# A change to a kernel

A Trainium2 kernel in raw Bass. Each change is traced through the code before it is run; then its result is given, and at the end why.

## The inputs

From the reference program:

~~~python
kernel_name = 'mk_adj_preln_d1_adj_r2_df2ebb'
_drawn_inputs = setup_inputs
def setup_inputs(seed: int=0):
    np.random.seed(seed)
    _w = jnp.asarray
    def _rec_inputs():
        import jax
        import jax.numpy as jnp
        _gk = jax.random.key(seed)
        x = -0.0001538 + 1 * jax.random.normal(jax.random.fold_in(_gk, 1), (32, 256, 384), jnp.float32)
        _a = jax.random.bernoulli(jax.random.fold_in(_gk, 2), 0.0625, (32, 256, 256))
        _a = jnp.logical_or(_a, jnp.eye(256, dtype=bool))
        adj = _a
        return (x, adj)
    x, adj = _rec_inputs()
    def _L0_gnn_setup():
        import jax, jax.numpy as jnp
        import numpy as np
        B, S, H = (4, 1024, 384)
        NUM_HEADS = 6
        HEAD_SIZE = H // NUM_HEADS
        NEG = -9000000000000000.0
        def _heads(x):
            b, s, _ = x.shape
            return x.reshape(b, s, NUM_HEADS, HEAD_SIZE).transpose(0, 2, 1, 3)
        key = jax.random.key(seed)
        ks = jax.random.split(key, 10)
        seq_inputs = jax.random.normal(ks[0], (B, S, H), dtype=jnp.float32)
        gm = jax.random.randint(ks[1], (B, S, S), 0, 2) > 0
        graph_mask = gm | jnp.eye(S, dtype=bool)[None]
        sc = 1.0 / np.sqrt(H)
        Wq = jax.random.normal(ks[2], (H, H), dtype=jnp.float32) * sc
        bq = jnp.zeros((H,), dtype=jnp.float32)
        Wk = jax.random.normal(ks[3], (H, H), dtype=jnp.float32) * sc
        bk = jnp.zeros((H,), dtype=jnp.float32)
        Wv = jax.random.normal(ks[4], (H, H), dtype=jnp.float32) * sc
        bv = jnp.zeros((H,), dtype=jnp.float32)
        Wf = jax.random.normal(ks[5], (H, H), dtype=jnp.float32) * sc
        bf = jnp.zeros((H,), dtype=jnp.float32)
        return {'seq_inputs': seq_inputs, 'Wq': Wq, 'bq': bq, 'Wk': Wk, 'bk': bk, 'Wv': Wv, 'bv': bv, 'Wf': Wf, 'bf': bf, 'graph_mask': graph_mask}
    _L0_gnn_all = _L0_gnn_setup()
    _L0_gnn_in = {k: v for k, v in _L0_gnn_all.items() if k in ('Wq', 'bq', 'Wk', 'bk', 'Wv', 'bv', 'Wf', 'bf')}
    del _L0_gnn_all
    return {'x': x, 'adj': adj, 'L0_gnn_Wq': _L0_gnn_in['Wq'], 'L0_gnn_bq': _L0_gnn_in['bq'], 'L0_gnn_Wk': _L0_gnn_in['Wk'], 'L0_gnn_bk': _L0_gnn_in['bk'], 'L0_gnn_Wv': _L0_gnn_in['Wv'], 'L0_gnn_bv': _L0_gnn_in['bv'], 'L0_gnn_Wf': _L0_gnn_in['Wf'], 'L0_gnn_bf': _L0_gnn_in['bf']}
def setup_inputs(seed=0):
    import zlib
    import numpy as np
    out = dict(_drawn_inputs(seed))
    spreads = {'L0_gnn_bq': (0.0, 0.8),
     'L0_gnn_bk': (0.0, 0.8),
     'L0_gnn_bv': (0.0, 0.1),
     'L0_gnn_bf': (0.0, 0.1)}
    factors = {}
    for name, (base, spread) in spreads.items():
        noise = np.random.default_rng([zlib.crc32(name.encode()), seed]).standard_normal(out[name].shape)
        drawn = base * np.exp(spread * noise) if base else spread * noise
        out[name] = jnp.asarray(drawn.astype(out[name].dtype))
    for name, factor in factors.items():
        out[name] = (out[name] * factor).astype(out[name].dtype)
    return out
~~~

## The kernel

This version passes the check below.

~~~python
import math
from contextlib import ExitStack
import concourse.bass as bass
from concourse import mybir
F32 = mybir.dt.float32
F16 = mybir.dt.float16
I32 = mybir.dt.int32
ALU = mybir.AluOpType
ACT = mybir.ActivationFunctionType
AX_X = mybir.AxisListType.X
P = 128
HEADS = 6
EPS = 1e-5
NEG = -9000000000000000.0
H_SCALE = 2.0 ** 10
P_SCALE = 2.0 ** 14
P_RAISE = math.log(P_SCALE)
TOP = 2.0 ** 14
LEAST = 2.0 ** -60
LEAST_QK = 2.0 ** -10
W_COL = (0, 1, 4)
EXPONENT = 0x7F800000
WARM_UPS = 22
WARM_UPS_MORE = 14
FAR = 3.0e38
RING = 4
def gnn_attention(nc, x, adj, Wq, bq, Wk, bk, Wv, bv, Wf, bf, out):
    B, S, H = x.shape
    D = H // HEADS
    C = H // P
    QT = S // P
    V1 = D + 1
    UNITS = QT * C
    GROUPS = UNITS // 2
    LAG = 4
    assert D * 2 == P and QT == 2 and C == 3 and B % 2 == 0
    ctx = ExitStack()
    with ctx:
        def sb(name, shape, dt):
            return ctx.enter_context(nc.sbuf_tensor(name, shape, dt))
        def bank(name):
            return ctx.enter_context(nc.psum_tensor(name, [P, 512], F32))
        def sem(name):
            return ctx.enter_context(nc.semaphore(name))
        w_raw = sb("w_raw", [P, 4, C, H], F32)
        w_hi = sb("w_hi", [P, 4, C, H], F16)
        w_lo = sb("w_lo", [P, 4, C, H], F16)
        qk_bias = sb("qk_bias", [P, 2, C], F32)
        qk_bias_s = sb("qk_bias_s", [P, 2, C], F32)
        bv_col = sb("bv_col", [P, C], F32)
        bv_wide = sb("bv_wide", [P, C, P], F32)
        bf_row = sb("bf_row", [1, H], F32)
        ones_row = sb("ones_row", [1, P], F32)
        bf_full = sb("bf_full", [P, H], F32)
        zeros = sb("zeros", [P, P], F32)
        ident = sb("ident", [P, P], F32)
        half = sb("half", [P, QT], F32)
        p_raise = sb("p_raise", [P, 1], F32)
        peak = sb("peak", [P, 6], F32)
        peak_all = sb("peak_all", [P, 6], F32)
        qkv_bound = sb("qkv_bound", [P, 6], F32)
        qkv_scale = sb("qkv_scale", [P, 6], F32)
        qkv_unscale = sb("qkv_unscale", [P, 6], F32)
        f_bound = sb("f_bound", [P, 1], F32)
        f_scale = sb("f_scale", [P, 1], F32)
        f_unscale = sb("f_unscale", [P, 1], F32)
        qkv_ratio = sb("qkv_ratio", [P, 3], F32)
        logit_product = sb("logit_product", [P, 2], F32)
        logit_unscale = sb("logit_unscale", [P, 1], F32)
        mask_scale = sb("mask_scale", [P, 1], F32)
        out_unscale = sb("out_unscale", [P, 1], F32)
        x_in = [sb(f"x_in{p}", [P, QT, H], F32) for p in range(RING)]
        adj_in = [sb(f"adj_in{p}", [P, QT, S], adj.dtype) for p in range(2)]
        residual = [sb(f"residual{p}", [P, QT, H], F32) for p in range(RING)]
        mask = [sb(f"mask{p}", [P, QT, S], F32) for p in range(2)]
        stats = sb("stats", [P, QT, 6], F32)
        mean_var = sb("mean_var", [P, QT, 2], F32)
        var_s = sb("var_s", [P, QT], F32)
        neg_mean = sb("neg_mean", [P, QT], F32)
        rstd = sb("rstd", [P, QT], F32)
        normed = sb("normed", [P, QT, H], F32)
        h_hi = [sb(f"h_hi{p}", [P, C, S], F16) for p in range(2)]
        h_lo = [sb(f"h_lo{p}", [P, C, S], F16) for p in range(2)]
        qk32 = [sb(f"qk32_{j}", [P, 2, S], F32) for j in range(C)]
        split = [[sb(f"split{p}_{j}", [P, 4, S], F16) for j in range(C)] for p in range(2)]
        v_hi = [sb(f"v_hi{p}", [P, QT, HEADS, V1], F16) for p in range(2)]
        v_lo = [sb(f"v_lo{p}", [P, QT, HEADS, D], F16) for p in range(2)]
        logits = [sb(f"logits{u}", [P, 2, S], F32) for u in range(3)]
        least = [sb(f"least{u}", [P, 2], F32) for u in range(3)]
        raised = [sb(f"raised{u}", [P, 2], F32) for u in range(3)]
        probs = [sb(f"probs{u}", [P, 2, S], F32) for u in range(3)]
        p_rows = [sb(f"p_rows{u}", [P, 2, 2, S], F16) for u in range(UNITS)]
        p_cols = [sb(f"p_cols{u}", [P, 2, 2, QT, P], F16) for u in range(UNITS)]
        inv_sum = [sb(f"inv_sum{t}", [P, HEADS], F32) for t in range(QT)]
        context = [sb(f"context{t}", [P, HEADS, D], F32) for t in range(QT)]
        ct_hi = [sb(f"ct_hi{t}", [P, C, P], F16) for t in range(QT)]
        ct_lo = [sb(f"ct_lo{t}", [P, C, P], F16) for t in range(QT)]
        result = [sb(f"result{t}", [P, H], F32) for t in range(QT)]
        score_bank = [bank("scores0"), bank("scores1")]
        peak_bank = bank("peaks")
        ctx_bank = bank("ctx")
        ring = [bank(f"ring{n}") for n in range(4)]
        R_HT = ring[0:2]
        R_QK = [ring[0], ring[3], ring[2]]
        R_V = [ring[3], ring[2]]
        R_CT = [ring[1], ring[0]]
        R_OUT = [ring[1], ring[3]]
        ctx_ps = ctx_bank[:, 0:HEADS * V1].rearrange("p (h d) -> p h d", h=HEADS)
        w_in = [sem(f"w_in{n}") for n in range(4)]
        small_in = sem("small_in")
        x_loaded = [sem(f"x_loaded{p}") for p in range(RING)]
        adj_loaded = [sem(f"adj_loaded{p}") for p in range(2)]
        p_placed = [sem(f"p_placed{u}") for u in range(UNITS)]
        out_stored = [sem(f"out_stored{t}") for t in range(QT)]
        dve_chain = sem("dve_chain")
        pool_const = sem("pool_const")
        peak_ready = sem("peak_ready")
        peaks_spread = sem("peaks_spread")
        peaks_joined = sem("peaks_joined")
        pool_chain = sem("pool_chain")
        scales_ready = sem("scales_ready")
        factors_ready = sem("factors_ready")
        wide_ready = sem("wide_ready")
        table_loaded = sem("table_loaded")
        w_hi_ready = sem("w_hi_ready")
        w_lo_ready = sem("w_lo_ready")
        bias_ps_ready = sem("bias_ps_ready")
        bf_ready = sem("bf_ready")
        ones_ready = sem("ones_ready")
        moments = sem("moments")
        var_ready = sem("var_ready")
        rstd_ready = sem("rstd_ready")
        norm_ready = sem("norm_ready")
        mask_ready = sem("mask_ready")
        residual_ready = sem("residual_ready")
        ht_ready = sem("ht_ready")
        h_hi_ready = sem("h_hi_ready")
        h_lo_ready = sem("h_lo_ready")
        qk_ready = sem("qk_ready")
        qk32_ready = sem("qk32_ready")
        qk_hi_ready = sem("qk_hi_ready")
        qk_lo_ready = sem("qk_lo_ready")
        v_ready = sem("v_ready")
        v_hi_ready = sem("v_hi_ready")
        v_lo_ready = sem("v_lo_ready")
        scores_ready = sem("scores_ready")
        logits_ready = sem("logits_ready")
        probs_ready = sem("probs_ready")
        raised_ready = sem("raised_ready")
        p_hi_ready = sem("p_hi_ready")
        p_lo_ready = sem("p_lo_ready")
        ctx_ready = sem("ctx_ready")
        inv_ready = sem("inv_ready")
        context_ready = sem("context_ready")
        ct_ready = sem("ct_ready")
        ct_hi_ready = sem("ct_hi_ready")
        ct_lo_ready = sem("ct_lo_ready")
        out_ready = sem("out_ready")
        result_ready = sem("result_ready")
        class Batch:
            def __init__(self, k):
                self.k, self.parity, self.slot = k, k % 2, k % RING
            def __add__(self, n):
                return Batch(self.k + n)
            def exists(self):
                return 0 <= self.k < B
            def count(self, per, extra=0):
                return self.k * per + extra
            def dma_count(self, buffers):
                return (self.k // buffers + 1) * 16
        def wait(eng, s, value):
            if value > 0:
                eng.wait_ge(s, value)
        def pair(j):
            return slice(j * P, (j + 1) * P)
        def w_scale(n):
            return f_scale[:, 0:1] if n == 3 else qkv_scale[:, W_COL[n]:W_COL[n] + 1]
        def cycles(cycle):
            for k in range(0, B + 2):
                cycle(Batch(k))
        x_v = x.rearrange("b (t p) h -> b p t h", p=P)
        adj_v = adj.rearrange("b (t p) k -> b p t k", p=P)
        out_v = out.rearrange("b (t p) h -> b t p h", p=P)
        block = ctx.enter_context(nc.Block())
        @block.sync
        def _(sp):
            def load_x(b):
                sp.dma_start(x_in[b.slot][:], x_v[b.k]).then_inc(x_loaded[b.slot], 16)
            def load_adj(b):
                sp.dma_start(adj_in[b.parity][:], adj_v[b.k]).then_inc(adj_loaded[b.parity], 16)
            def store(b, t):
                wait(sp, result_ready, b.count(2, t + 1))
                sp.dma_start(out_v[b.k, t], result[t][:]).then_inc(out_stored[t], 16)
            def transpose_probs(b, u):
                wait(sp, p_lo_ready, b.count(UNITS, u + 1))
                sp.dma_start_transpose(p_cols[u][:].rearrange("p w a s q -> p (w a s) q"),
                                       p_rows[u][:].rearrange("p w a k -> p (w a k)")).then_inc(p_placed[u], 16)
            def load_w(n, W):
                sp.dma_start(w_raw[:, n], W.rearrange("(c p) n -> p c n", p=P)).then_inc(w_in[n], 16)
            load_x(Batch(0))
            load_w(0, Wq)
            load_w(1, Wk)
            load_w(2, Wv)
            load_w(3, Wf)
            load_adj(Batch(0))
            for k in range(1, RING):
                load_x(Batch(k))
            load_adj(Batch(1))
            sp.wait_ge(mask_ready, 2)
            load_adj(Batch(2))
            def cycle(b):
                here, before, front = b.exists(), (b + -1).exists(), (b + 1).exists()
                if before:
                    transpose_probs(b + -1, 4)
                if (b + -2).exists():
                    store(b + -2, 0)
                if before:
                    transpose_probs(b + -1, 5)
                if here:
                    transpose_probs(b, 0)
                if (b + -2).exists():
                    store(b + -2, 1)
                if here and (b + 4).exists():
                    wait(sp, residual_ready, b.count(2, 2))
                    load_x(b + 4)
                if here:
                    transpose_probs(b, 1)
                if here:
                    transpose_probs(b, 2)
                if (b + 3).exists() and front:
                    wait(sp, mask_ready, (b + 1).count(2, 2))
                    load_adj(b + 3)
                if here:
                    transpose_probs(b, 3)
            cycles(cycle)
            for t in range(QT):
                sp.wait_ge(out_stored[t], 16 * (B + 1))
        @block.gpsimd
        def _(pool):
            def normalise(b):
                wait(pool, var_ready, b.count(2, 2))
                pool.tensor_tensor(rstd[:], var_s[:], half[:], ALU.pow).then_inc(rstd_ready, 1)
                pool.wait_ge(rstd_ready, b.count(1, 1))
                wait(pool, ht_ready, b.count(2, 0))
                for t in range(QT):
                    pool.tensor_scalar(normed[:, t], x_in[b.slot][:, t], neg_mean[:, t:t + 1],
                                       rstd[:, t:t + 1], ALU.add, ALU.mult).then_inc(norm_ready, 1)
            def make_mask(b):
                wait(pool, adj_loaded[b.parity], b.dma_count(2))
                wait(pool, logits_ready, (b + -1).count(2 * UNITS, 0))
                for t in range(QT):
                    pool.tensor_scalar(mask[b.parity][:, t], adj_in[b.parity][:, t], -1.0,
                                       mask_scale[:, 0:1], ALU.add, ALU.mult).then_inc(mask_ready, 1)
            def split_lo(b, j):
                wait(pool, qk_hi_ready, b.count(C, j + 1))
                pool.tensor_tensor(split[b.parity][j][:, 0:4:3, :], qk32[j][:], split[b.parity][j][:, 1:3, :],
                                   ALU.subtract).then_inc(qk_lo_ready, 1)
            def add_bias(b):
                wait(pool, x_loaded[b.slot], b.dma_count(RING))
                if (b + -RING).exists():
                    wait(pool, result_ready, (b + -RING).count(2, 2))
                for t in range(QT):
                    pool.tensor_tensor(residual[b.slot][:, t], x_in[b.slot][:, t], bf_full[:],
                                       ALU.add).then_inc(residual_ready, 1)
            def probs_lo(b, u):
                wait(pool, p_hi_ready, b.count(UNITS, u + 1))
                pool.tensor_tensor(p_rows[u][:, 1], probs[u % 3][:], p_rows[u][:, 0],
                                   ALU.subtract).then_inc(p_lo_ready, 1)
            pool.memset(ident[:], 0.0).then_inc(pool_const, 1)
            pool.memset(half[:], -0.5).then_inc(pool_const, 1)
            pool.memset(ones_row[:], 1.0).then_inc(pool_const, 1)
            pool.memset(p_raise[:], P_RAISE).then_inc(pool_const, 1)
            pool.wait_ge(pool_const, 4)
            pool.affine_select(out=ident[:], in_=ident[:], compare_op=ALU.not_equal, fill=1.0, base=0,
                               pattern=[[-1, P]], channel_multiplier=1).then_inc(pool_const, 1)
            normalise(Batch(0))
            def chained(count):
                pool.wait_ge(pool_chain, count)
            pool.wait_ge(small_in, 64)
            pool.wait_ge(scales_ready, 1)
            pool.tensor_tensor(qkv_ratio[:, 0:2], qkv_scale[:, 2:4], qkv_unscale[:, 0:2],
                               ALU.mult).then_inc(pool_chain, 1)
            pool.tensor_tensor(logit_product[:, 0:1], qkv_unscale[:, 2:3], qkv_unscale[:, 3:4],
                               ALU.mult).then_inc(pool_chain, 1)
            pool.tensor_tensor(logit_product[:, 1:2], qkv_scale[:, 2:3], qkv_scale[:, 3:4],
                               ALU.mult).then_inc(pool_chain, 1)
            for n in range(2):
                pool.tensor_scalar(qk_bias_s[:, n], qk_bias[:, n], qkv_scale[:, 2 + n:3 + n], None,
                                   ALU.mult).then_inc(factors_ready, 1)
            chained(3)
            pool.tensor_scalar(qkv_ratio[:, 0:2], qkv_ratio[:, 0:2], 1.0 / H_SCALE, None,
                               ALU.mult).then_inc(factors_ready, 1)
            pool.tensor_scalar(logit_unscale[:], logit_product[:, 0:1], -1.0 / D ** 0.5, None,
                               ALU.mult).then_inc(factors_ready, 1)
            pool.tensor_scalar(mask_scale[:], logit_product[:, 1:2], -NEG * D ** 0.5, None,
                               ALU.mult).then_inc(factors_ready, 1)
            pool.wait_ge(factors_ready, 5)
            make_mask(Batch(0))
            split_lo(Batch(0), 0)
            normalise(Batch(1))
            split_lo(Batch(0), 1)
            split_lo(Batch(0), 2)
            pool.wait_ge(bf_ready, 1)
            add_bias(Batch(0))
            def cycle(b):
                here, before, front = b.exists(), (b + -1).exists(), (b + 1).exists()
                if before:
                    probs_lo(b + -1, 5)
                if (b + 2).exists():
                    normalise(b + 2)
                if here:
                    probs_lo(b, 0)
                if front:
                    make_mask(b + 1)
                if here:
                    probs_lo(b, 1)
                if front:
                    split_lo(b + 1, 0)
                if here:
                    probs_lo(b, 2)
                if front:
                    split_lo(b + 1, 1)
                if here:
                    probs_lo(b, 3)
                if front:
                    add_bias(b + 1)
                if here:
                    probs_lo(b, 4)
                if front:
                    split_lo(b + 1, 2)
            cycles(cycle)
        @block.scalar
        def _(act):
            def exps(b, u):
                wait(act, p_lo_ready, b.count(UNITS, u - 2))
                wait(act, logits_ready, b.count(2 * UNITS, 2 * u + 2))
                act.activation(raised[u % 3][:], least[u % 3][:], ACT.Identity,
                               bias=p_raise[:, 0:1]).then_inc(raised_ready, 1)
                wait(act, raised_ready, b.count(UNITS, u + 1))
                for a in range(2):
                    act.activation(probs[u % 3][:, a], logits[u % 3][:, a], ACT.Exp,
                                   bias=raised[u % 3][:, a:a + 1], scale=-1.0).then_inc(probs_ready, 1)
            def probs_hi(b, u):
                wait(act, probs_ready, b.count(2 * UNITS, 2 * u + 2))
                act.activation(p_rows[u][:, 0], probs[u % 3][:], ACT.Copy).then_inc(p_hi_ready, 1)
            def h_hi_part(b):
                for n, (c0, c1, src) in enumerate(((0, 2, R_HT[0]), (2, 3, R_HT[1]))):
                    wait(act, ht_ready, b.count(2, n + 1))
                    act.activation(h_hi[b.parity][:, c0:c1].rearrange("p c s -> p (c s)"),
                                   src[:, 0:(c1 - c0) * S], ACT.Relu).then_inc(h_hi_ready, 1)
            def qk_full(b, j):
                wait(act, qk_ready, b.count(C, j + 1))
                for n in range(2):
                    act.activation(qk32[j][:, n], R_QK[j][:, n * S:(n + 1) * S], ACT.Identity,
                                   bias=qk_bias_s[:, n, j:j + 1], scale=qkv_ratio[:, n:n + 1])\
                       .then_inc(qk32_ready, 1)
            def v_hi_part(b, t):
                wait(act, v_ready, b.count(2, t + 1))
                act.activation(v_hi[b.parity][:, t, :, 0:D], R_V[t][:, 0:H].rearrange("p (h d) -> p h d", d=D),
                               ACT.Copy, scale=qkv_ratio[:, 2:3]).then_inc(v_hi_ready, 1)
            def context_hi(b, t):
                wait(act, ct_ready, b.count(2, t + 1))
                act.activation(ct_hi[t][:].rearrange("p c q -> p (c q)"), R_CT[t][:, 0:H],
                               ACT.Copy).then_inc(ct_hi_ready, 1)
            def weights_hi(n, cols=slice(0, H)):
                act.activation(w_hi[:, n, :, cols], w_raw[:, n, :, cols], ACT.Copy,
                               scale=w_scale(n)).then_inc(w_hi_ready, 1)
            def load_column(dst, src):
                act.dma_start(dst, src.rearrange("(c p) -> p c", p=P),
                              allow_slow_non_contiguous=True).then_inc(small_in, 16)
            load_column(qk_bias[:, 0], bq)
            load_column(qk_bias[:, 1], bk)
            load_column(bv_col[:], bv)
            act.dma_start(bf_row[:], bf.rearrange("(a n) -> a n", a=1)).then_inc(small_in, 16)
            act.wait_ge(dve_chain, 1)
            act.wait_ge(pool_const, 5)
            act.activation(bv_wide[:, 0], zeros[:], ACT.Exp).then_inc(table_loaded, 1)
            act.wait_ge(table_loaded, 1)
            h_hi_part(Batch(0))
            act.wait_ge(scales_ready, 1)
            for j in range(C):
                for n in range(2):
                    weights_hi(n, pair(j))
            act.wait_ge(factors_ready, 5)
            qk_full(Batch(0), 0)
            act.wait_ge(small_in, 64)
            for c in range(C):
                act.activation(bv_wide[:, c], zeros[:], ACT.Identity,
                               bias=bv_col[:, c:c + 1]).then_inc(wide_ready, 1)
            qk_full(Batch(0), 1)
            qk_full(Batch(0), 2)
            act.wait_ge(bias_ps_ready, 1)
            act.activation(bf_full[:], ctx_bank[:, 0:H], ACT.Copy).then_inc(bf_ready, 1)
            act.wait_ge(scales_ready, 2)
            weights_hi(2)
            def cycle(b):
                here, before, front = b.exists(), (b + -1).exists(), (b + 1).exists()
                if front:
                    h_hi_part(b + 1)
                if here:
                    exps(b, 0)
                    probs_hi(b, 0)
                if here:
                    if b.k != 0:
                        v_hi_part(b, 1)
                    exps(b, 1)
                    probs_hi(b, 1)
                if b.k == 0:
                    v_hi_part(b, 0)
                    v_hi_part(b, 1)
                if front:
                    qk_full(b + 1, 0)
                if before:
                    context_hi(b + -1, 0)
                if here:
                    exps(b, 2)
                    probs_hi(b, 2)
                if front:
                    qk_full(b + 1, 1)
                if here:
                    exps(b, 3)
                    probs_hi(b, 3)
                if front:
                    qk_full(b + 1, 2)
                if here:
                    exps(b, 4)
                    probs_hi(b, 4)
                if b.k == 0:
                    act.wait_ge(scales_ready, 3)
                    weights_hi(3)
                if before:
                    context_hi(b + -1, 1)
                if here:
                    exps(b, 5)
                    probs_hi(b, 5)
                if front:
                    v_hi_part(b + 1, 0)
            cycles(cycle)
        @block.vector
        def _(dve):
            chain = [0]
            def step(*instructions):
                for i in instructions:
                    i.then_inc(dve_chain, 1)
                chain[0] += len(instructions)
                dve.wait_ge(dve_chain, chain[0])
            def mask_and_max(b, u):
                t, j = u // C, u % C
                wait(dve, scores_ready, b.count(GROUPS, u // 2 + 1))
                if u == 0:
                    wait(dve, mask_ready, b.count(2, 2))
                wait(dve, probs_ready, b.count(2 * UNITS, 2 * u - 4))
                for a in range(2):
                    dve.tensor_tensor_reduce(
                        out=logits[u % 3][:, a], in0=score_bank[a][:, u % 2 * S:(u % 2 + 1) * S],
                        in1=mask[b.parity][:, t], scale=logit_unscale[:, 0:1], scalar=FAR,
                        op0=ALU.add, op1=ALU.min, accum_out=least[u % 3][:, a:a + 1]).then_inc(logits_ready, 1)
            def h_lo_part(b):
                for n, (c0, c1, src) in enumerate(((0, 2, R_HT[0]), (2, 3, R_HT[1]))):
                    wait(dve, h_hi_ready, b.count(2, n + 1))
                    dve.scalar_tensor_tensor(
                        out=h_lo[b.parity][:, c0:c1].rearrange("p c s -> p (c s)"), in0=src[:, 0:(c1 - c0) * S],
                        scalar=0.0, in1=h_hi[b.parity][:, c0:c1].rearrange("p c s -> p (c s)"),
                        op0=ALU.max, op1=ALU.subtract).then_inc(h_lo_ready, 1)
            def qk_hi_part(b, j):
                wait(dve, qk32_ready, b.count(2 * C, 2 * j + 2))
                dve.tensor_copy(split[b.parity][j][:, 1:3], qk32[j][:]).then_inc(qk_hi_ready, 1)
            def v_lo_part(b, t):
                wait(dve, v_hi_ready, b.count(2, t + 1))
                dve.scalar_tensor_tensor(
                    out=v_lo[b.parity][:, t], in0=R_V[t][:, 0:H].rearrange("p (h d) -> p h d", d=D),
                    scalar=qkv_ratio[:, 2:3], in1=v_hi[b.parity][:, t, :, 0:D],
                    op0=ALU.mult, op1=ALU.subtract).then_inc(v_lo_ready, 1)
            def divide(b, t):
                wait(dve, ctx_ready, b.count(UNITS, C * (t + 1)))
                dve.reciprocal(inv_sum[t][:], ctx_ps[:, :, D]).then_inc(inv_ready, 1)
                dve.wait_ge(inv_ready, b.count(2, t + 1))
                dve.tensor_tensor(context[t][:], ctx_ps[:, :, 0:D],
                                  inv_sum[t][:].unsqueeze(2).to_broadcast([P, HEADS, D]),
                                  ALU.mult).then_inc(context_ready, 1)
            def context_lo(b, t):
                wait(dve, ct_hi_ready, b.count(2, t + 1))
                dve.tensor_tensor(ct_lo[t][:].rearrange("p c q -> p (c q)"), R_CT[t][:, 0:H],
                                  ct_hi[t][:].rearrange("p c q -> p (c q)"),
                                  ALU.subtract).then_inc(ct_lo_ready, 1)
            def finish(b, t):
                wait(dve, out_ready, b.count(2, t + 1))
                wait(dve, residual_ready, b.count(2, t + 1))
                wait(dve, out_stored[t], b.count(16, 16))
                dve.scalar_tensor_tensor(out=result[t][:], in0=R_OUT[t][:, 0:H], scalar=out_unscale[:, 0:1],
                                         in1=residual[b.slot][:, t], op0=ALU.mult,
                                         op1=ALU.add).then_inc(result_ready, 1)
            def layer_stats(b, parts):
                if 0 in parts:
                    wait(dve, x_loaded[b.slot], b.dma_count(RING))
                for t in parts:
                    dve.bn_stats(out=stats[:, t], in_=x_in[b.slot][:, t]).then_inc(moments, 1)
                if 1 not in parts:
                    return
                for t in range(QT):
                    dve.wait_ge(moments, b.count(4, t + 1))
                    dve.bn_aggr(out=mean_var[:, t], in_=stats[:, t]).then_inc(moments, 1)
                dve.wait_ge(moments, b.count(4, 4))
                wait(dve, norm_ready, b.count(2, 0))
                dve.tensor_scalar(var_s[:], mean_var[:, :, 1], EPS, H_SCALE ** -2, ALU.add,
                                  ALU.mult).then_inc(var_ready, 1)
                dve.tensor_scalar(neg_mean[:], mean_var[:, :, 0], -1.0, None,
                                  ALU.mult).then_inc(var_ready, 1)
            def weight_peak(n, out):
                dve.wait_ge(w_in[n], 16)
                dve.tensor_reduce(out, w_raw[:, n].rearrange("p c n -> p (c n)"), AX_X, ALU.max,
                                  apply_absolute_value=True).then_inc(peak_ready, 1)
            def powers(cols, bounds, scales, unscales, nth):
                step(dve.tensor_scalar(bounds[:, cols].bitcast(I32), bounds[:, cols].bitcast(I32), EXPONENT, None,
                                       ALU.bitwise_and))
                step(dve.tensor_scalar(unscales[:, cols], bounds[:, cols], 1.0 / TOP, None, ALU.mult))
                dve.reciprocal(scales[:, cols], unscales[:, cols]).then_inc(scales_ready, 1)
                dve.wait_ge(scales_ready, nth)
            def join_peaks(spread, cols, nth):
                dve.wait_ge(peaks_spread, nth)
                n = cols.stop - cols.start
                dve.tensor_reduce(peak_all[:, cols], spread[:, 0:n * P].rearrange("p (n q) -> p n q", n=n), AX_X,
                                  ALU.max).then_inc(peaks_joined, 1)
                dve.wait_ge(peaks_joined, nth)
            def weights_lo(n, nth, cols=slice(0, H)):
                dve.wait_ge(w_hi_ready, nth)
                dve.scalar_tensor_tensor(
                    out=w_lo[:, n, :, cols], in0=w_raw[:, n, :, cols], scalar=w_scale(n),
                    in1=w_hi[:, n, :, cols], op0=ALU.mult, op1=ALU.subtract).then_inc(w_lo_ready, 1)
            for t in range(QT):
                dve.sem_inc(out_stored[t], 16)
            step(dve.memset(zeros[:], 0.0))
            for p in range(2):
                dve.memset(v_hi[p][:, :, :, D:V1], 1.0).then_inc(ones_ready, 1)
            layer_stats(Batch(0), (0, 1))
            weight_peak(0, peak[:, 0:1])
            weight_peak(1, peak[:, 1:2])
            dve.wait_ge(small_in, 64)
            for n in range(2):
                dve.tensor_reduce(peak[:, 2 + n:3 + n], qk_bias[:, n], AX_X, ALU.max,
                                  apply_absolute_value=True).then_inc(peak_ready, 1)
            join_peaks(peak_bank, slice(0, 4), 1)
            step(dve.tensor_scalar(qkv_bound[:, 0:2], peak_all[:, 0:2], LEAST, None, ALU.max),
                 dve.scalar_tensor_tensor(out=qkv_bound[:, 2:4], in0=peak_all[:, 0:2], scalar=float(H),
                                          in1=peak_all[:, 2:4], op0=ALU.mult, op1=ALU.add))
            step(dve.tensor_scalar(qkv_bound[:, 2:4], qkv_bound[:, 2:4], LEAST_QK, None, ALU.max))
            powers(slice(0, 4), qkv_bound, qkv_scale, qkv_unscale, 1)
            h_lo_part(Batch(0))
            for j in range(C):
                for n in range(2):
                    weights_lo(n, 2 * j + n + 1, pair(j))
            qk_hi_part(Batch(0), 0)
            layer_stats(Batch(1), (0, 1))
            qk_hi_part(Batch(0), 1)
            weight_peak(2, peak[:, 4:5])
            qk_hi_part(Batch(0), 2)
            join_peaks(peak_bank, slice(4, 5), 2)
            step(dve.tensor_scalar(qkv_bound[:, 4:5], peak_all[:, 4:5], LEAST, None, ALU.max),
                 dve.tensor_scalar(qkv_bound[:, 5:6], peak_all[:, 4:5], float(H), LEAST, ALU.mult, ALU.max))
            powers(slice(4, 6), qkv_bound, qkv_scale, qkv_unscale, 2)
            step(dve.scalar_tensor_tensor(out=qkv_ratio[:, 2:3], in0=qkv_scale[:, 5:6], scalar=1.0 / H_SCALE,
                                          in1=qkv_unscale[:, 4:5], op0=ALU.mult, op1=ALU.mult))
            weights_lo(2, 7)
            def scale_output():
                join_peaks(ring[1], slice(5, 6), 3)
                step(dve.tensor_scalar(f_bound[:], peak_all[:, 5:6], LEAST, None, ALU.max))
                powers(slice(0, 1), f_bound, f_scale, f_unscale, 3)
                step(dve.tensor_tensor(out_unscale[:], qkv_unscale[:, 5:6], f_unscale[:], ALU.mult))
            def cycle(b):
                here, before, front = b.exists(), (b + -1).exists(), (b + 1).exists()
                if here:
                    mask_and_max(b, 0)
                if before:
                    divide(b + -1, 0)
                if front:
                    h_lo_part(b + 1)
                if here:
                    mask_and_max(b, 1)
                if b.k == 0:
                    v_lo_part(b, 0)
                if here:
                    v_lo_part(b, 1)
                if (b + -2).exists():
                    finish(b + -2, 1)
                if b.k == 0:
                    weight_peak(3, peak[:, 5:6])
                    layer_stats(b + 2, (0, 1))
                if here:
                    mask_and_max(b, 2)
                if front:
                    qk_hi_part(b + 1, 0)
                if before:
                    context_lo(b + -1, 0)
                if here:
                    mask_and_max(b, 3)
                if before:
                    divide(b + -1, 1)
                if front:
                    qk_hi_part(b + 1, 1)
                if (b + 3).exists():
                    layer_stats(b + 3, (0,))
                if b.k == 0:
                    scale_output()
                if here:
                    mask_and_max(b, 4)
                if front:
                    qk_hi_part(b + 1, 2)
                if (b + 3).exists():
                    layer_stats(b + 3, (1,))
                if here:
                    mask_and_max(b, 5)
                if b.k == 0:
                    weights_lo(3, 8)
                if before:
                    finish(b + -1, 0)
                    context_lo(b + -1, 1)
                if front:
                    v_lo_part(b + 1, 0)
            cycles(cycle)
        @block.tensor
        def _(pe):
            def three(out_ap, a_hi, a_lo, m_hi, m_lo, first, last):
                pe.matmul(out_ap, a_hi, m_hi, start=first, stop=False)
                pe.matmul(out_ap, a_hi, m_lo, start=False, stop=False)
                return pe.matmul(out_ap, a_lo, m_hi, start=False, stop=last)
            def transpose_h(b):
                for t in range(QT):
                    wait(pe, norm_ready, b.count(2, t + 1))
                for n, (c0, c1, dst) in enumerate(((0, 2, R_HT[0]), (2, 3, R_HT[1]))):
                    if (b + -3).exists():
                        if n == 0:
                            wait(pe, ct_lo_ready, (b + -3).count(2, 2))
                        else:
                            wait(pe, result_ready, (b + -3).count(2, 1))
                    for c in range(c0, c1):
                        for t in range(QT):
                            o = (c - c0) * S + t * P
                            mm = pe.transpose(dst[:, o:o + P], normed[:, t, c * P:(c + 1) * P], ident[:])
                    mm.then_inc(ht_ready, 1)
            def project_qk(b, j, parts=(0, 1)):
                if j == 0:
                    wait(pe, h_lo_ready, b.count(2, 2))
                if j == 1 and (b + -3).exists():
                    wait(pe, result_ready, (b + -3).count(2, 2))
                elif j == 1 and (b + -1).exists():
                    wait(pe, v_lo_ready, (b + -1).count(2, 1))
                if j == 2 and (b + -1).exists():
                    wait(pe, v_lo_ready, (b + -1).count(2, 2))
                for n in parts:
                    if not (b + -1).exists():
                        pe.wait_ge(w_lo_ready, 2 * j + n + 1)
                    for c in range(C):
                        col = pair(j)
                        mm = three(R_QK[j][:, n * S:(n + 1) * S], w_hi[:, n, c, col], w_lo[:, n, c, col],
                                   h_hi[b.parity][:, c], h_lo[b.parity][:, c], c == 0, c == C - 1)
                if 1 in parts:
                    mm.then_inc(qk_ready, 1)
            def project_v(b, t, chunks=range(C)):
                if not (b + -1).exists():
                    pe.wait_ge(w_lo_ready, 7)
                    pe.wait_ge(ones_ready, 2)
                if 0 in chunks:
                    wait(pe, qk32_ready, b.count(2 * C, 4 + 2 * t))
                for c in chunks:
                    tok = slice(t * P, (t + 1) * P)
                    mm = three(R_V[t][:, 0:H], h_hi[b.parity][:, c, tok], h_lo[b.parity][:, c, tok],
                               w_hi[:, 2, c], w_lo[:, 2, c], c == 0, c == C - 1)
                if C - 1 in chunks:
                    mm.then_inc(v_ready, 1)
            def scores(b, g):
                for u in (2 * g, 2 * g + 1):
                    if u < C:
                        wait(pe, qk_hi_ready, b.count(C, u + 1))
                        wait(pe, qk_lo_ready, b.count(C, u + 1))
                wait(pe, logits_ready, b.count(2 * UNITS, 4 * g))
                for u in (2 * g, 2 * g + 1):
                    t, tile = u // C, split[b.parity][u % C]
                    for n, (q, k) in enumerate(((1, 2), (1, 3), (0, 2))):
                        for a in range(2):
                            own = slice(D * a, D * a + D)
                            mm = pe.matmul(score_bank[a][:, u % 2 * S:(u % 2 + 1) * S],
                                           tile[own, q, t * P:(t + 1) * P], tile[own, k],
                                           start=(n == 0), stop=(n == 2))
                mm.then_inc(scores_ready, 1)
            def apply_probs(b, u):
                t, j = u // C, u % C
                wait(pe, p_placed[u], b.count(16, 16))
                if u == 0:
                    wait(pe, v_lo_ready, b.count(2, 2))
                if j == 0:
                    wait(pe, context_ready, b.count(2, t))
                for a in range(2):
                    h = 2 * j + a
                    for s in range(QT):
                        hi, lo = p_cols[u][:, 0, a, s], p_cols[u][:, 1, a, s]
                        vh, vl = v_hi[b.parity][:, s, h], v_lo[b.parity][:, s, h]
                        pe.matmul(ctx_ps[:, h], hi, vh, start=(s == 0), stop=False)
                        pe.matmul(ctx_ps[:, h, 0:D], hi, vl, start=False, stop=False)
                        mm = pe.matmul(ctx_ps[:, h], lo, vh, start=False, stop=(s == QT - 1))
                mm.then_inc(ctx_ready, 1)
            def transpose_context(b, t):
                wait(pe, context_ready, b.count(2, t + 1))
                if t == 0 and (b + -1).exists():
                    wait(pe, result_ready, (b + -1).count(2, 1))
                if t == 1 and (b + 2).exists():
                    wait(pe, qk32_ready, (b + 2).count(2 * C, 2))
                for c in range(C):
                    mm = pe.transpose(R_CT[t][:, c * P:(c + 1) * P],
                                      context[t][:, 2 * c:2 * c + 2].rearrange("p h d -> p (h d)"), ident[:])
                mm.then_inc(ct_ready, 1)
            def project_out(b, t):
                wait(pe, ct_lo_ready, b.count(2, t + 1))
                if t == 1 and (b + 2).exists():
                    wait(pe, v_lo_ready, (b + 2).count(2, 1))
                for c in range(C):
                    mm = three(R_OUT[t][:, 0:H], ct_hi[t][:, c], ct_lo[t][:, c],
                               w_hi[:, 3, c], w_lo[:, 3, c], c == 0, c == C - 1)
                mm.then_inc(out_ready, 1)
            pe.wait_ge(dve_chain, 1)
            for _ in range(WARM_UPS):
                pe.matmul(ring[2][:, 0:P], zeros[:], zeros[:], start=True, stop=True)
            def spread_peaks(bank, cols):
                for n in range(cols.start, cols.stop):
                    o = (n - cols.start) * P
                    mm = pe.transpose(bank[:, o:o + P], peak[:, n:n + 1].to_broadcast([P, P]), ident[:])
                mm.then_inc(peaks_spread, 1)
            pe.wait_ge(pool_const, 5)
            transpose_h(Batch(0))
            pe.wait_ge(peak_ready, 4)
            spread_peaks(peak_bank, slice(0, 4))
            for _ in range(WARM_UPS_MORE):
                pe.matmul(ring[2][:, 0:P], zeros[:], zeros[:], start=True, stop=True)
            for j in range(C):
                project_qk(Batch(0), j)
            pe.wait_ge(small_in, 64)
            pe.matmul(ctx_bank[:, 0:H], ones_row[:], bf_row[:], start=True, stop=False)
            pe.wait_ge(wide_ready, C)
            pe.wait_ge(w_in[3], 16)
            for c in range(C):
                mm = pe.matmul(ctx_bank[:, 0:H], bv_wide[:, c], w_raw[:, 3, c], start=False, stop=(c == C - 1))
            mm.then_inc(bias_ps_ready, 1)
            pe.wait_ge(peak_ready, 5)
            pe.wait_ge(peaks_joined, 1)
            spread_peaks(peak_bank, slice(4, 5))
            def cycle(b):
                here, before, front = b.exists(), (b + -1).exists(), (b + 1).exists()
                def attend(u):
                    if here and u % 2 == 0:
                        scores(b, u // 2)
                    if u < LAG:
                        if before:
                            apply_probs(b + -1, UNITS - LAG + u)
                    elif here:
                        apply_probs(b, u - LAG)
                attend(0)
                if front:
                    transpose_h(b + 1)
                if (b + -2).exists():
                    project_out(b + -2, 1)
                attend(1)
                if b.k == 0:
                    project_v(b, 0)
                    project_v(b, 1)
                if front:
                    project_qk(b + 1, 0)
                attend(2)
                if before:
                    transpose_context(b + -1, 0)
                if front:
                    project_qk(b + 1, 1)
                if b.k == 0:
                    pe.wait_ge(peak_ready, 6)
                    spread_peaks(ring[1], slice(5, 6))
                attend(3)
                if front:
                    project_qk(b + 1, 2)
                if b.k == 0:
                    pe.wait_ge(bf_ready, 1)
                attend(4)
                if b.k == 1:
                    pe.wait_ge(w_lo_ready, 8)
                if before:
                    project_out(b + -1, 0)
                if front:
                    project_v(b + 1, 0, (0,))
                attend(5)
                if before:
                    transpose_context(b + -1, 1)
                if front:
                    project_v(b + 1, 0, (1, 2))
                    project_v(b + 1, 1)
            cycles(cycle)
_INS = ['x', 'adj', 'L0_gnn_Wq', 'L0_gnn_bq', 'L0_gnn_Wk', 'L0_gnn_bk', 'L0_gnn_Wv', 'L0_gnn_bv',
        'L0_gnn_Wf', 'L0_gnn_bf']
def kernel(**inputs):
    import numpy as _np
    import concourse.bacc as _bacc
    from concourse import mybir as _mybir
    from concourse.bass_utils import run_bass_kernel_spmd as _run
    nc = _bacc.Bacc("TRN2", target_bir_lowering=False, num_devices=1)
    arrays, args = {}, []
    for name in _INS:
        a = _np.ascontiguousarray(inputs[name])
        arrays[f"in_{name}_dram"] = a
        args.append(nc.dram_tensor(f"in_{name}_dram", a.shape, _mybir.dt.from_np(a.dtype), kind="ExternalInput").ap())
    args.append(nc.dram_tensor("out_0_dram", inputs['x'].shape, F32, kind="ExternalOutput").ap())
    gnn_attention(nc, *args)
    r = _run(nc, [arrays], core_ids=[0])
    return r.results[0]["out_0_dram"]
~~~

## The check

Each version is built for the chip and then run in the instruction-level simulator with its race detector on. The run must end, and the outputs must be finite and agree with the reference within bounds. A version can fail by a data race, a semaphore race, a deadlock, NaN or inf, wrong values, a read of memory that it has not written, or a refusal by the build. The simulator fills memory that was never written with NaN and refuses most reads of bytes that still belong to an earlier tile.

## Change 1, to the kernel above

~~~diff
--- before.py
+++ after.py
@@ -79,8 +79,8 @@
         neg_mean = sb("neg_mean", [P, QT], F32)
         rstd = sb("rstd", [P, QT], F32)
         normed = sb("normed", [P, QT, H], F32)
-        h_hi = [sb(f"h_hi{p}", [P, C, S], F16) for p in range(2)]
-        h_lo = [sb(f"h_lo{p}", [P, C, S], F16) for p in range(2)]
+        h_rows = sb("h_rows", [P, 2, C, QT, P], F16)
+        h_cols = [sb(f"h_cols{p}", [P, 2, C, S], F16) for p in range(2)]
         qk32 = [sb(f"qk32_{j}", [P, 2, S], F32) for j in range(C)]
         split = [[sb(f"split{p}_{j}", [P, 4, S], F16) for j in range(C)] for p in range(2)]
         v_hi = [sb(f"v_hi{p}", [P, QT, HEADS, V1], F16) for p in range(2)]
@@ -136,6 +136,7 @@
         ht_ready = sem("ht_ready")
         h_hi_ready = sem("h_hi_ready")
         h_lo_ready = sem("h_lo_ready")
+        h_placed = sem("h_placed")
         qk_ready = sem("qk_ready")
         qk32_ready = sem("qk32_ready")
         qk_hi_ready = sem("qk_hi_ready")
@@ -175,6 +176,7 @@
             return slice(j * P, (j + 1) * P)
         def w_scale(n):
             return f_scale[:, 0:1] if n == 3 else qkv_scale[:, W_COL[n]:W_COL[n] + 1]
+        BY_PE = 2
         def cycles(cycle):
             for k in range(0, B + 2):
                 cycle(Batch(k))
@@ -195,6 +197,10 @@
                 wait(sp, p_lo_ready, b.count(UNITS, u + 1))
                 sp.dma_start_transpose(p_cols[u][:].rearrange("p w a s q -> p (w a s) q"),
                                        p_rows[u][:].rearrange("p w a k -> p (w a k)")).then_inc(p_placed[u], 16)
+            def transpose_h(b):
+                wait(sp, h_lo_ready, b.count(2, 2))
+                sp.dma_start_transpose(h_cols[b.parity][:].rearrange("p w c (t k) -> p (w c t) k", k=P),
+                                       h_rows[:].rearrange("p w c t n -> p (w c t n)")).then_inc(h_placed, 16)
             def load_w(n, W):
                 sp.dma_start(w_raw[:, n], W.rearrange("(c p) n -> p c n", p=P)).then_inc(w_in[n], 16)
             load_x(Batch(0))
@@ -225,6 +231,8 @@
                     load_x(b + 4)
                 if here:
                     transpose_probs(b, 1)
+                if (b + 2).exists():
+                    transpose_h(b + 2)
                 if here:
                     transpose_probs(b, 2)
                 if (b + 3).exists() and front:
@@ -241,7 +249,7 @@
                 wait(pool, var_ready, b.count(2, 2))
                 pool.tensor_tensor(rstd[:], var_s[:], half[:], ALU.pow).then_inc(rstd_ready, 1)
                 pool.wait_ge(rstd_ready, b.count(1, 1))
-                wait(pool, ht_ready, b.count(2, 0))
+                wait(pool, ht_ready if b.k <= BY_PE else h_lo_ready, b.count(2, 0))
                 for t in range(QT):
                     pool.tensor_scalar(normed[:, t], x_in[b.slot][:, t], neg_mean[:, t:t + 1],
                                        rstd[:, t:t + 1], ALU.add, ALU.mult).then_inc(norm_ready, 1)
@@ -346,8 +354,14 @@
             def h_hi_part(b):
                 for n, (c0, c1, src) in enumerate(((0, 2, R_HT[0]), (2, 3, R_HT[1]))):
                     wait(act, ht_ready, b.count(2, n + 1))
-                    act.activation(h_hi[b.parity][:, c0:c1].rearrange("p c s -> p (c s)"),
+                    act.activation(h_cols[b.parity][:, 0, c0:c1].rearrange("p c s -> p (c s)"),
                                    src[:, 0:(c1 - c0) * S], ACT.Relu).then_inc(h_hi_ready, 1)
+            def h_hi_rows(b):
+                wait(act, h_placed, (b.k - BY_PE) * 16)
+                for t in range(QT):
+                    wait(act, norm_ready, b.count(2, t + 1))
+                    act.activation(h_rows[:, 0, :, t], normed[:, t].rearrange("p (c n) -> p c n", n=P),
+                                   ACT.Relu).then_inc(h_hi_ready, 1)
             def qk_full(b, j):
                 wait(act, qk_ready, b.count(C, j + 1))
                 for n in range(2):
@@ -395,7 +409,7 @@
             weights_hi(2)
             def cycle(b):
                 here, before, front = b.exists(), (b + -1).exists(), (b + 1).exists()
-                if front:
+                if b.k == 0:
                     h_hi_part(b + 1)
                 if here:
                     exps(b, 0)
@@ -410,6 +424,8 @@
                     v_hi_part(b, 1)
                 if front:
                     qk_full(b + 1, 0)
+                if (b + 2).exists():
+                    h_hi_rows(b + 2)
                 if before:
                     context_hi(b + -1, 0)
                 if here:
@@ -459,9 +475,15 @@
                 for n, (c0, c1, src) in enumerate(((0, 2, R_HT[0]), (2, 3, R_HT[1]))):
                     wait(dve, h_hi_ready, b.count(2, n + 1))
                     dve.scalar_tensor_tensor(
-                        out=h_lo[b.parity][:, c0:c1].rearrange("p c s -> p (c s)"), in0=src[:, 0:(c1 - c0) * S],
-                        scalar=0.0, in1=h_hi[b.parity][:, c0:c1].rearrange("p c s -> p (c s)"),
+                        out=h_cols[b.parity][:, 1, c0:c1].rearrange("p c s -> p (c s)"), in0=src[:, 0:(c1 - c0) * S],
+                        scalar=0.0, in1=h_cols[b.parity][:, 0, c0:c1].rearrange("p c s -> p (c s)"),
                         op0=ALU.max, op1=ALU.subtract).then_inc(h_lo_ready, 1)
+            def h_lo_rows(b):
+                for t in range(QT):
+                    wait(dve, h_hi_ready, b.count(2, t + 1))
+                    dve.scalar_tensor_tensor(
+                        out=h_rows[:, 1, :, t], in0=normed[:, t].rearrange("p (c n) -> p c n", n=P),
+                        scalar=0.0, in1=h_rows[:, 0, :, t], op0=ALU.max, op1=ALU.subtract).then_inc(h_lo_ready, 1)
             def qk_hi_part(b, j):
                 wait(dve, qk32_ready, b.count(2 * C, 2 * j + 2))
                 dve.tensor_copy(split[b.parity][j][:, 1:3], qk32[j][:]).then_inc(qk_hi_ready, 1)
@@ -572,7 +594,7 @@
                     mask_and_max(b, 0)
                 if before:
                     divide(b + -1, 0)
-                if front:
+                if b.k == 0:
                     h_lo_part(b + 1)
                 if here:
                     mask_and_max(b, 1)
@@ -591,6 +613,8 @@
                     qk_hi_part(b + 1, 0)
                 if before:
                     context_lo(b + -1, 0)
+                if (b + 2).exists():
+                    h_lo_rows(b + 2)
                 if here:
                     mask_and_max(b, 3)
                 if before:
@@ -627,19 +651,18 @@
                 for t in range(QT):
                     wait(pe, norm_ready, b.count(2, t + 1))
                 for n, (c0, c1, dst) in enumerate(((0, 2, R_HT[0]), (2, 3, R_HT[1]))):
-                    if (b + -3).exists():
-                        if n == 0:
-                            wait(pe, ct_lo_ready, (b + -3).count(2, 2))
-                        else:
-                            wait(pe, result_ready, (b + -3).count(2, 1))
                     for c in range(c0, c1):
                         for t in range(QT):
                             o = (c - c0) * S + t * P
                             mm = pe.transpose(dst[:, o:o + P], normed[:, t, c * P:(c + 1) * P], ident[:])
                     mm.then_inc(ht_ready, 1)
             def project_qk(b, j, parts=(0, 1)):
-                if j == 0:
+                if j == 0 and b.k < BY_PE:
                     wait(pe, h_lo_ready, b.count(2, 2))
+                elif j == 0:
+                    wait(pe, h_placed, (b.k - BY_PE + 1) * 16)
+                if j == 0 and (b + -3).exists():
+                    wait(pe, ct_lo_ready, (b + -3).count(2, 2))
                 if j == 1 and (b + -3).exists():
                     wait(pe, result_ready, (b + -3).count(2, 2))
                 elif j == 1 and (b + -1).exists():
@@ -652,7 +675,7 @@
                     for c in range(C):
                         col = pair(j)
                         mm = three(R_QK[j][:, n * S:(n + 1) * S], w_hi[:, n, c, col], w_lo[:, n, c, col],
-                                   h_hi[b.parity][:, c], h_lo[b.parity][:, c], c == 0, c == C - 1)
+                                   h_cols[b.parity][:, 0, c], h_cols[b.parity][:, 1, c], c == 0, c == C - 1)
                 if 1 in parts:
                     mm.then_inc(qk_ready, 1)
             def project_v(b, t, chunks=range(C)):
@@ -663,7 +686,7 @@
                     wait(pe, qk32_ready, b.count(2 * C, 4 + 2 * t))
                 for c in chunks:
                     tok = slice(t * P, (t + 1) * P)
-                    mm = three(R_V[t][:, 0:H], h_hi[b.parity][:, c, tok], h_lo[b.parity][:, c, tok],
+                    mm = three(R_V[t][:, 0:H], h_cols[b.parity][:, 0, c, tok], h_cols[b.parity][:, 1, c, tok],
                                w_hi[:, 2, c], w_lo[:, 2, c], c == 0, c == C - 1)
                 if C - 1 in chunks:
                     mm.then_inc(v_ready, 1)
@@ -753,7 +776,7 @@
                     elif here:
                         apply_probs(b, u - LAG)
                 attend(0)
-                if front:
+                if b.k == 0:
                     transpose_h(b + 1)
                 if (b + -2).exists():
                     project_out(b + -2, 1)
~~~

### Trace

1. Diff hunks, in order.
 - Buffers: `h_hi`/`h_lo` pairs go. `h_rows` [128,2,3,2,128] F16 and `h_cols[0..1]` [128,2,3,256] F16 come.
 - Semaphore `h_placed` and constant `BY_PE = 2` are added.
 - SP: `transpose_h(b)` moves `h_rows` to `h_cols[parity]`, called for b+2 after `transpose_probs(b, 1)`.
 - Pool: `normalise` waits on `ht_ready` up to batch 2, then on `h_lo_ready`.
 - ACT: `h_hi_part` is retargeted and runs only for batches 0 and 1; `h_hi_rows(b+2)` is new.
 - DVE: the same for `h_lo_part` and `h_lo_rows(b+2)`.
 - PE: `transpose_h` loses two waits and runs only for batches 0 and 1; `project_qk` gains `h_placed` and `ct_lo_ready`; matmul operands become `h_cols`.

2. Space. Old halves were 4 × 1536 = 6144 B; new are 3072 + 2 × 3072 = 9216 B, growth 3072 B. The large tiles sum to roughly 156 KB, far below 208 KiB. One more semaphore leaves the count under the 256 on the core, of which some are reserved.

3. Is the transposed layout right? The passing transpose takes (w a k), eight 128-column blocks, and writes `p_cols[k, block, row]`. The new source is "p (w c t n)", 12 blocks, with partition = token in t and n = feature in chunk c. The destination "p (w c t) k" puts block (w,c,t) at column t·128+k of `h_cols[n, w, c]`. That is feature on partitions, token along S, as the batch 0 PE transpose gives (`o = (c-c0)*S + t*P`). It is 2-byte, SBUF to SBUF, issued from SP, 128 partitions, and each 3072-byte tile is a multiple of 32. The Trainium skill's DMA page asks for these, and warns of two transpose streams; every transpose here is on SP, so there is one.

4. Values and operands. `h_hi_rows` writes Relu(normed) to `h_rows[:, 0, :, t]`, [128,3,128] on both sides. `h_lo_rows` computes max(normed,0) − hi into half 1. All operands start on partition 0. This is the same split the PSUM path made. Both t and both halves are written before the DMA, since SP waits `h_lo_ready` 2b+2.

5. Counts. `h_hi_ready` and `h_lo_ready` gain 2 per batch on both paths. Batches 0 and 1 bring each to 4; `h_hi_rows(2)` brings 6. `ht_ready` stops at 4. `normalise(2)` waits `ht_ready` 4, reachable; `normalise(3)` waits `h_lo_ready` 6, from `h_lo_rows(2)`. With B=32, the last, `h_hi_rows(31)` in cycle 29, waits `h_placed` 29·16 = 464, reached by transposes of batches 2..30 (29 of them). `project_qk(2,0)` waits 16, `project_qk(31,0)` waits 480 from 30 transposes. All match.

6. Can `normed` be overwritten early? For batch 2, `ht_ready` 4 proves the PE reads of batch 1 ended. For batch b ≥ 3, `h_lo_ready` 2b proves DVE reads of b−1 ended, and each DVE piece waited on the ACT piece through `h_hi_ready`. Both readers are covered.

7. Can `h_rows` be overwritten under the DMA? ACT waits `h_placed` (b−2)·16, the full count for batch b−1, before writing half 0. DVE writes half 1 only after `h_hi_ready` for b, which inherits that wait. For b=2 there is no earlier reader. SP then issues the next transpose only after that chain, so two DMAs never fill `h_placed` together, the shared-semaphore trap.

8. Can the DMA for b+2 overwrite `h_cols[b%2]` while PE reads batch b? There is no direct PE wait on SP. SP waits `h_lo_ready` for b+2. On DVE in cycle b, `v_lo_part(b, 1)` comes before `h_lo_rows(b + 2)` and waits `v_hi_ready` 2b+2; ACT reached that after `v_ready` 2b+2, the last matmul of `project_v(b,1)`. For b=0, `project_v(0,·)` is in PE cycle 0 and DVE takes both `v_lo_part`s first. For b=1 and b=29 the projection is in the previous PE cycle and the same line holds. This closes the hazard.

9. Waits lost with the PE transposes: `ct_lo_ready` for ring[0], `result_ready` for ring[1].
 - ring[0]: cycle 3 runs `project_qk(4,0)` over `R_CT[1]` of batch 1, written in cycle 2. The moved wait is `ct_lo_ready` (4−3)·2+2 = 4, batch 1's last. The ACT reader precedes the DVE one.
 - ring[0] in cycle 1: `project_qk(2,0)` overwrites QK of batch 1. `scores(1,0)` first waits `qk_lo_ready` 5, hence `qk32` of j=0 was produced.
 - ring[1]: the next writer is now `transpose_context(b-1,0)`, which waits `result_ready` of b−2, count (2,1), the reader `finish(b-2,0)`.
 - ring[1] peaks in cycle 0: `join_peaks` reads before `mask_and_max(0,5)` on DVE; `scores(1,0)` waits `logits_ready` 12 ahead of `transpose_context(0,0)`. Ordered.
 - The batch 1 transposes still have `h_lo_ready` 4 in `project_qk(1,0)` before ring[0] is reused; DVE also precedes the `peak_ready` 6 increment with `h_lo_part(1)`.

10. Does a cycle of waits form? Cycle 0: ACT does `v_hi_part(0,0/1)` and `qk_full(1,0)`, then `h_hi_rows(2)` needs `norm_ready` 6. Pool `normalise(2)` needs `var_ready` 6 from `layer_stats(2)`, placed on DVE after `v_lo_part(0,1)`; what these need from ACT is supplied by earlier ACT work. It also needs `norm_ready` 4, from the prologue.
 Middle cycle b: `normalise(b+2)` needs `h_lo_ready` and `var_ready` from DVE cycle b−1. ACT's `h_placed` 16b needs SP cycle b−1. DVE `h_lo_rows(b+2)` follows `context_lo(b-1,0)`, whose ACT partner follows `h_hi_rows(b+2)` but does not need DVE's later work. PE `project_qk(b+1,0)` needs the transpose issued in SP cycle b−1; SP's earlier items there include `store(b-3,1)` and `load_x(b+3)`, which rest on DVE cycle b−1 before `h_lo_rows` and Pool cycle b−2. No arrow returns. The last transposes are at cycle 29; cycles 30–33 add none.

11. Slot reuse elsewhere. `load_x(b+4)` waits `residual_ready`; Pool ran `normalise(b)` earlier in its queue, so `x_in` is not tied to the removed PE work. `neg_mean` and `var_s` still wait `norm_ready` in `layer_stats`.

12. Forecast: the riskiest new access is the DMA write into `h_cols[b%2]`, closed only indirectly by `v_lo_part(b, 1)` ahead of `h_lo_rows(b + 2)`. Every other reuse has a matching count. The remaining doubt is a builder limit on the 1536-column transpose, which no printed line shows. A pass is expected.

Verdict before the run: it passes the check (chance of passing: 88 in 100).

### Result

The version passed the check. It also gave the right result on a Trainium2 chip.

## Why change 1 passed

A near version deadlocked:

~~~text
DeadlockException: Deadlock detected!
simulate(): machine quiescent with 69 timeline(s) still parked — deadlock:
  core 0 I-1850: parked on SemWait { wait: SyncWait { sync_type: semaphore, id: 144, ant_name: Some("qk_ready"), wait_mode: sem_ge_imm, wait_value: Some(4), wait_reg: None }, receive_overhead_ns: 8 }
  core 0 I-4165: parked on SemWait { wait: SyncWait { sync_type: semaphore, id: 151, ant_name: Some("scores_ready"), wait_mode: sem_ge_imm, wait_value: Some(2), wait_reg: None }, receive_overhead_ns: 7 }
[cut]
~~~

From that version to this one:

~~~diff
--- before.py
+++ after.py
@@ -410,4 +410,6 @@
             def cycle(b):
                 here, before, front = b.exists(), (b + -1).exists(), (b + 1).exists()
+                if b.k == 0:
+                    h_hi_part(b + 1)
                 if here:
                     exps(b, 0)
@@ -593,4 +595,6 @@
                 if before:
                     divide(b + -1, 0)
+                if b.k == 0:
+                    h_lo_part(b + 1)
                 if here:
                     mask_and_max(b, 1)
@@ -773,4 +777,6 @@
                         apply_probs(b, u - LAG)
                 attend(0)
+                if b.k == 0:
+                    transpose_h(b + 1)
                 if (b + -2).exists():
                     project_out(b + -2, 1)
~~~

The weakest point is the handoff at `BY_PE = 2`. Batches 0 and 1 still go through PE transposes. The first `h_hi_rows` and `h_lo_rows` call is for batch 2, so batch 1 is fed only by the three `if b.k == 0:` calls in cycle 0.

The near version lacks them. `h_lo_ready` then stops at 2, while `project_qk(1, 0)` waits for 4 (`b.count(2, 2)`). PE is likely parked there; its line is not in the excerpt. Behind it, `qk_ready` never reaches 4, the value `qk_full(1, 0)` needs, which fits I-1850. `scores(0, 1)` sits in `attend(2)`, after `project_qk(1, 0)`, so `scores_ready` stays at 1 while `mask_and_max(0, 2)` needs 2, which fits I-4165. The row path cannot help: `normalise(2)` waits for `ht_ready` 4, and without `transpose_h(1)` it stays at 2.

With the calls, `ht_ready`, `h_hi_ready` and `h_lo_ready` all reach 4, and the row path then continues the last two at 6. The rule comes from the code: each absolute wait value needs its increments from work placed ahead of it. The message confirms the stall.

The buffer reuse is held too: `v_lo_part(b, 1)` precedes `h_lo_rows(b + 2)`, which SP awaits before overwriting `h_cols`.

The trace in hindsight. Step 5 decided it: batches 0 and 1 bring the counts to 4, then `h_hi_rows(2)` brings 6. Step 10 adds the placement argument, and step 8 closes the DMA overwrite of `h_cols`.

Step 10 has one false phrase, "The last transposes are at cycle 29; cycles 30–33 add none". That holds for the `h_rows` transposes only. SP still issues `transpose_probs` in cycles 30 to 32, the last being for batch 31, units 4 and 5. The verdict does not rest on it.

The doubt in step 12, a builder limit on the 1536-column transpose, was a guess. The build accepted it, and the chip run gave the right result.

To carry over. When a pipeline stage changes route after its first batches, count each shared semaphore across the handoff batch. Check that the last batch on the old route still has its producer calls on every engine, placed before the first wait that needs them.
